# A change to a kernel

A Trainium2 kernel in raw Bass. Each change is traced through the code before it is run; then its result is given, and at the end why.

## The inputs

The reference program's inputs, by name, type and shape:

~~~text
L0_attn_x: float32 [2, 512, 256]
L0_attn_W_in: float32 [1312, 256]
L0_attn_conv_w: float32 [768, 4]
L0_attn_conv_b: float32 [768]
L0_attn_dt_bias: float32 [32]
L0_attn_A_log: float32 [32]
L0_attn_D: float32 [32]
L0_attn_norm_w: float32 [512]
L0_attn_W_out: float32 [256, 512]
L0_ffn_gate_w: float32 [256, 768]
L0_ffn_up_w: float32 [256, 768]
L0_ffn_down_w: float32 [768, 256]
L0_ffn_gate_scale: float32 [768]
L0_ffn_up_scale: float32 [768]
L0_ffn_down_scale: float32 [256]
~~~

## The kernel

This version passes the check below. Parts that the changes do not touch are left out, as marked.

~~~python
from contextlib import ExitStack
import concourse.bass as bass
from concourse import mybir
ALU = mybir.AluOpType
ACT = mybir.ActivationFunctionType
F32 = mybir.dt.float32
F32R = mybir.dt.float32r
BF16 = mybir.dt.bfloat16
U32 = mybir.dt.uint32
P = 128
LC = 64
NS = 128
HP = 16
LN_EPS = 1e-5
RMS_EPS = 1e-6
DT_MIN, DT_MAX = 0.001, 0.1
EXPONENT = 0x7F800000
E4M3_MIN_NORMAL = 2.0 ** -6
ROUND_TO_E4M3 = 1.5 * 2.0 ** 20
CONV_ORDER = (4, 5, 0, 1, 2, 3)
BANKS = [
    [("xn_0", 0), ("w_c0", 0), ("conv_3", 0), ("dtok", 1)] + [("xtok", n) for n in range(8)]
# ... lines 23 to 35 left out
def number_jobs():
    found = {}
    for k, users in enumerate(BANKS):
        before, fills = None, 0
        for job in users:
            fills += job[0] not in ("inter", "down")
            found[job] = k, before, fills
            before = job
    return found
def mamba_and_ffn_block(nc, x, w_in, conv_w, conv_b, dt_bias, a_log, d_skip, norm_w, w_out,
                        gate_w, up_w, down_w, gate_scale, up_scale, down_scale, out):
    NB, S, DIM = x.shape
    H = a_log.shape[0]
    HID = norm_w.shape[0]
    CONV = conv_w.shape[0]
    I = gate_w.shape[1]
    TAPS = conv_w.shape[1]
    NT = S // P
    NN = NB * NT
    NC = S // LC
    KT = DIM // P
    NM = HID // P
    NV = CONV // P
    NI = I // P
    NG = H // 2
    GM = NG // NM
    SH = S // 2
    NP = NI * 2 * NB
    Z_STEPS = (4, 5, 6, 7)
    BY_TANH = NP // 2
    JOB = number_jobs()
    with ExitStack() as ctx:
        def sb(name, shape, dt=F32):
            return ctx.enter_context(nc.sbuf_tensor(name, shape, dt))
        def sem(name):
            return ctx.enter_context(nc.semaphore(name))
        bank = [ctx.enter_context(nc.psum_tensor(f"bank{i}", [P, 512], F32)) for i in range(8)]
        cs_dram = nc.dram_tensor("cs_scratch", [NB, H, S], F32).ap()
        ident = sb("ident", [P, P])
# ... lines 75 to 78 left out
        ones = sb("ones", [P, 1])
        minus_half = sb("minus_half", [P, NT])
        convw = sb("convw", [P, NV, TAPS])
        convb = sb("convb", [P, NV])
        heads = sb("heads", [P, 4])
        dcol = sb("dcol", [P, NM])
        normw = sb("normw", [P, NM])
        gscale = sb("gscale", [P, NI])
        uscale = sb("uscale", [P, NI])
        dscale = sb("dscale", [P, DIM])
        half_gscale = sb("half_gscale", [P, NI])
        guscale = sb("guscale", [P, NI])
        w_hi = sb("w_hi", [P, KT, 2 * HID + 2 * NS + H], F32R)
        w_lo = sb("w_lo", [P, KT, 2 * HID + 2 * NS + H], F32R)
        woT = sb("woT", [P, NM, DIM])
        diag_d = sb("diag_d", [P, NM, P])
        gate_q = sb("gate_q", [P, KT, I], F32R)
        up_q = sb("up_q", [P, KT, I], F32R)
        down_q = sb("down_q", [P, NI, DIM], F32R)
        x_sb = sb("x_sb", [P, NN, DIM])
        stats = sb("stats", [P, NT, 6])
        meanvar = sb("meanvar", [P, NT, 2])
        var_eps = sb("var_eps", [P, NT])
        rstd = sb("rstd", [P, NT])
        shift = sb("shift", [P, NT])
        xn = sb("xn", [P, NT, DIM])
        xn_hi = sb("xn_hi", [P, NB, KT, S], F32R)
        xn_lo = sb("xn_lo", [P, NB, KT, S], F32R)
        xbc = sb("xbc", [P, NB, NV, S])
        sz = sb("sz", [P, NB, NM, S])
        dtA = sb("dtA", [P, S])
        csT = sb("csT", [H, S])
# ... lines 111 to 150 left out
        front_params_in, norm_w_in, d_skip_in, scales_in = (
            sem(n) for n in ("front_params_in", "norm_w_in", "d_skip_in", "scales_in"))
        ident_zero, ident_ready = sem("ident_zero"), sem("ident_ready")
        masks_step, masks_ready = sem("masks_step"), sem("masks_ready")
        zeros_ready, half_ready = sem("zeros_ready"), sem("half_ready")
        stats_done, meanvar_done, var_ready, rstd_ready, xn_ready = (
            sem(n) for n in ("stats_done", "meanvar_done", "var_ready", "rstd_ready", "xn_ready"))
        shift_ready = sem("shift_ready")
        w_hi_ready, w_lo_ready, wo_ready = sem("w_hi_ready"), sem("w_lo_ready"), sem("wo_ready")
        expo_step, magic_ready, added, ffn_q_ready = (
            sem("expo_step"), sem("magic_ready"), sem("added"), sem("ffn_q_ready"))
        xn_hi_ready, xn_lo_ready = sem("xn_hi_ready"), sem("xn_lo_ready")
        dt_exp, dt_ln, dt_clipped, da_ready = sem("dt_exp"), sem("dt_ln"), sem("dt_clipped"), sem("da_ready")
        a_exp, a_neg = sem("a_exp"), sem("a_neg")
        dtok_ready, dtok_step, da_split = sem("dtok_ready"), sem("dtok_step"), sem("da_split")
        csT_ready, cs_stored, decays_ready, cs_s_ready = (
            sem(n) for n in ("csT_ready", "cs_stored", "decays_ready", "cs_s_ready"))
        cs_spread = [sem(f"cs_spread{i}") for i in range(3)]
        tap_done, tap_step, conv_done, silu_done, sz_ready = (
            sem(n) for n in ("tap_done", "tap_step", "conv_done", "silu_done", "sz_ready"))
        cbm_ready, xdt_ready, xdiag_ready, xw_ready, btok_ready, diag_ready = (
            sem(n) for n in ("cbm_ready", "xdt_ready", "xdiag_ready", "xw_ready", "btok_ready", "diag_ready"))
        state_scaled, state_ready, inter_done, inter_zero, inter_ready = (
            sem(n) for n in ("state_scaled", "state_ready", "inter_done", "inter_zero", "inter_ready"))
        seg_ready, seg_capped, seg_exp, mix_ready = (
            sem("seg_ready"), sem("seg_capped"), sem("seg_exp"), sem("mix_ready"))
        half_scales_ready, scales_ready, tanh_applied = (
            sem(n) for n in ("half_scales_ready", "scales_ready", "tanh_applied"))
        gate_ready, fuse_ready, hi_ready, lo_ready, down_done = (
            sem(n) for n in ("gate_ready", "fuse_ready", "hi_ready", "lo_ready", "down_done"))
        y_ready, square_ready, sq2_ready, sqsum_ready = (
            sem(n) for n in ("y_ready", "square_ready", "sq2_ready", "sqsum_ready"))
        ms_ready, rrms_ready, ffn_out, ffn_added, res_ready, stored = (
            sem(n) for n in ("ms_ready", "rrms_ready", "ffn_out", "ffn_added", "res_ready", "stored"))
        def wait_filled(eng, name, n=0):
            k, _, fills = JOB[name, n]
            eng.wait_ge(full[k], fills)
            return bank[k]
        def bank_of(name, n=0):
            return bank[JOB[name, n][0]]
        def states_before(c):
            return c - c // NC
        def wait_states_made(eng, n):
            c = 2 * n + 1 if (2 * n + 1) % NC != NC - 1 else 2 * n
            eng.wait_ge(state_ready, states_before(c) + 1)
        def by_head(ap, shape):
            return ap.unsqueeze(2).broadcast_to(shape)
        def read_out(name, n):
            kind, _, i = name.rpartition("_")
            i = int(i) if i.isdigit() else 0
            return {
                "w": lambda: (w_lo_ready, 1 + ("b0", "b1", "a0", "a1", "c0", "c1").index(name[2:])),
                "wo": lambda: (wo_ready, 2 * i + 2),
                "xn": lambda: (xn_lo_ready, n * KT + i + 1),
                "dt": lambda: (dt_exp, n + 1),
                "conv": lambda: (conv_done, n * NV + CONV_ORDER.index(i) + 1),
                "dtok": lambda: (dtok_step, 3 * n + 2),
                "cs": lambda: (cs_s_ready, 4 * n + 4),
                "csT": lambda: (csT_ready, n + 1),
                "z": lambda: (sz_ready, n * NM + i + 1),
                "gu": lambda: (fuse_ready, n + 1),
                "down": lambda: (ffn_out, 2 * n + 2),
                "xtok": lambda: (xdt_ready, n + 1),
                "btcb": lambda: (cbm_ready, 4 * n + 4),
                "s": lambda: (state_ready, states_before(n) + 1),
                "inter": lambda: (inter_ready, n + 1),
                "y": lambda: (y_ready, n + 1),
                "out": lambda: (res_ready, n + 1),
            }[kind or name]()
        block = ctx.enter_context(nc.Block())
        @block.sync
        def _(sp):
            w_rows = w_in[0:10 * P, :].rearrange("(r p) k -> p r k", p=P)
            def load_x(h):
                b, half = divmod(h, 2)
                sp.dma_start(x_sb[:, 2 * h:2 * h + 2, :],
                             x[b, half * SH:(half + 1) * SH, :].rearrange("(t p) k -> p t k", p=P)).then_inc(x_in[h], 16)
            load_x(0)
            load_x(1)
            sp.dma_start(w_nat[:, 8:10, :], w_rows[:, 8:10, :]).then_inc(w_b_in, 16)
            sp.dma_start(w_dt_nat[0:H, :], w_in[10 * P:10 * P + H, :]).then_inc(w_b_in, 16)
            sp.dma_start(w_nat[:, 4:8, :], w_rows[:, 4:8, :]).then_inc(w_a_in, 16)
# ... lines 233 to 242 left out
            with nc.allow_non_contiguous_dma(reason="small parameters"):
                for m in range(NM):
                    sp.dma_start(dcol[:, m:m + 1], bass.AP(tensor=d_skip.tensor, offset=m * (P // HP),
                                                           ap=[[1, P // HP], [0, HP], [1, 1]])).then_inc(d_skip_in, 16)
                sp.dma_start(gscale[:, :], gate_scale.rearrange("(m p) -> p m", p=P)).then_inc(scales_in, 16)
                sp.dma_start(uscale[:, :], up_scale.rearrange("(m p) -> p m", p=P)).then_inc(scales_in, 16)
                sp.dma_start(dscale[:, :], down_scale.partition_broadcast(P)).then_inc(scales_in, 16)
            def store_cs(b):
                sp.wait_ge(csT_ready, b + 1)
                sp.dma_start(cs_dram[b], csT[:, :]).then_inc(cs_stored, 16)
# ... lines 253 to 267 left out
            def store(n):
                b, t = divmod(n, NT)
                sp.wait_ge(res_ready, n + 1)
                sp.dma_start(out[b, t * P:(t + 1) * P, :], x_sb[:, n, :]).then_inc(stored, 16)
# ... lines 272 to 279 left out
            for n in range(NN - 5, NN):
                store(n)
            sp.wait_ge(stored, 16 * NN)
        @block.gpsimd
        def _(pool):
            pool.memset(ident[:, :], 0.0).then_inc(ident_zero, 1)
            pool.memset(minus_half[:, :], -0.5).then_inc(half_ready, 1)
            pool.memset(tri[:, :], 1.0).then_inc(masks_step, 1)
# ... lines 288 to 297 left out
            def reciprocal_std(b):
                pool.wait_ge(var_ready, b + 1)
                pool.wait_ge(half_ready, 1)
                pool.tensor_tensor(rstd[:, :], var_eps[:, :], minus_half[:, :], ALU.pow).then_inc(rstd_ready, 1)
            def round_weights(i, nat, q, arrived):
                pool.wait_ge(magic_ready, i + 1)
                pool.wait_ge(arrived, 16)
                pool.tensor_tensor(nat, nat, magic[i % 2], ALU.add).then_inc(added, 1)
                pool.wait_ge(added, i + 1)
                pool.tensor_tensor(q[:, :, :].rearrange("p k i -> p (k i)"), nat, magic[i % 2],
                                   ALU.subtract).then_inc(ffn_q_ready, 1)
            def segments(n, parts=(0, 1)):
                b, t = divmod(n, NT)
                pool.wait_ge(cs_spread[n % 3], 32 * (n // 3 + 1))
                pool.wait_ge(cs_s_ready, 4 * (b + 1))
                for part in parts:
                    gs = slice(part * NG // 2, (part + 1) * NG // 2)
                    seg = mix[:, n % 3, gs, :].rearrange("p g (e l) -> p g e l", l=LC)
                    at_s = cs_s[:, b, gs, 2 * t:2 * t + 2]
                    pool.tensor_tensor(seg, at_s.unsqueeze(3).broadcast_to([P, NG // 2, 2, LC]), seg,
                                       ALU.subtract).then_inc(seg_ready, 1)
            def decayed_x(n):
                b, t = divmod(n, NT)
                pool.wait_ge(decays_ready, 3 * (b + 1))
                pool.wait_ge(xdt_ready, n + 1)
                if n >= 2:
                    wait_states_made(pool, n - 2)
                pool.tensor_tensor(xw[:, n % 2, :].rearrange("p (h q) -> p h q", q=HP),
                                   xdt[:, n % 2, :].rearrange("p (h q) -> p h q", q=HP),
                                   by_head(decay_out[:, b, t, :], [P, H, HP]), ALU.mult).then_inc(xw_ready, 1)
            def fuse_low(k):
                pool.wait_ge(hi_ready, k + 1)
                if k >= 3:
                    pool.wait_ge(down_done, k - 2)
                pool.tensor_tensor(fuse_lo[:, k % 3, :], fuse[:, k % 3, :], fuse_hi[:, k % 3, :].bitcast(F32),
                                   ALU.subtract).then_inc(lo_ready, 1)
            def add_ffn(n):
                pool.wait_ge(ffn_out, n + 1)
                pool.tensor_tensor(x_sb[:, n, :], x_sb[:, n, :], ffn[:, n % 2, :], ALU.add).then_inc(ffn_added, 1)
            def sum_squares(n):
                pool.wait_ge(square_ready, n + 1)
                pool.tensor_tensor(sq2[:, :, :], square[:, 0:2, :], square[:, 2:4, :], ALU.add).then_inc(sq2_ready, 1)
                pool.wait_ge(sq2_ready, n + 1)
                if n:
                    wait_filled(pool, "out", n - 1)
                pool.tensor_tensor(sqsum[:, :], sq2[:, 0, :], sq2[:, 1, :], ALU.add).then_inc(sqsum_ready, 1)
            def reciprocal_rms(n):
                pool.wait_ge(ms_ready, n + 1)
                pool.tensor_tensor(rrms[:, n % 2:n % 2 + 1], ms[:, n % 2:n % 2 + 1], minus_half[:, 0:1],
                                   ALU.pow).then_inc(rrms_ready, 1)
            def zero_inter(b):
                if b:
                    wait_filled(pool, "y", b * NT - 2)
                pool.memset(inter[0:LC, b * NT % 2, :], 0.0).then_inc(inter_zero, 1)
            reciprocal_std(0)
# ... lines 353 to 359 left out
            for j in range(NP // 2):
                fuse_low(j)
                if j == NI + 1:
                    add_ffn(0)
                    add_ffn(1)
                if j in (NI - 1, NI):
                    segments(0, (j - NI + 1,))
                if j == NI + 2:
                    decayed_x(0)
                if j in (NI + 3, NI + 4):
                    segments(1, (j - NI - 3,))
            fuse_low(NP // 2)
            fuse_low(NP // 2 + 1)
            for n in range(NN + 1):
                k = NP // 2 + 2 * n
                if 0 < n < NN:
                    sum_squares(n - 1)
                if n == 0:
                    decayed_x(1)
                if k + 2 < NP:
                    fuse_low(k + 2)
                if 0 < n < NN - 1:
                    decayed_x(n + 1)
                if n:
                    reciprocal_rms(n - 1)
                if k + 3 < NP:
                    fuse_low(k + 3)
                if n + 2 < NN:
                    segments(n + 2)
                if n == NT - 1:
                    zero_inter(1)
# ... lines 391 to 400 left out
        def _(pe):
            def claim(name, n=0):
                k, before, _ = JOB[name, n]
                if before:
                    pe.wait_ge(*read_out(*before))
                return bank[k]
            def fill(name, n=0):
                return full[JOB[name, n][0]]
            def turn(dst, src, n):
                return pe.transpose(dst, src, ident[0:n, 0:n])
            def turn_w_in(name, arrived, count, blocks):
                pe.wait_ge(arrived, count)
                for k in range(KT):
                    to = claim(f"{name}{k}")
                    for n, r in enumerate(blocks):
                        rows = P if r < 10 else H
                        src = w_nat[:, r, k * P:(k + 1) * P] if r < 10 else w_dt_nat[0:H, k * P:(k + 1) * P]
                        last = turn(to[:, n * P:n * P + rows], src, rows)
                    last.then_inc(fill(f"{name}{k}"), 1)
            def turn_w_out():
                pe.wait_ge(w_out_in, 16)
                for n in range(2):
                    to = claim(f"wo_{n}")
                    for i in range(2):
                        for r in range(2):
                            m = 2 * n + i
                            last = turn(to[:, i * DIM + r * P:i * DIM + (r + 1) * P],
                                        wo_nat[:, r, m * P:(m + 1) * P], P)
                    last.then_inc(fill(f"wo_{n}"), 1)
            def turn_xn(b):
                for k in range(KT):
                    to = claim(f"xn_{k}", b)
                    for t in range(NT):
                        pe.wait_ge(xn_ready, b * NT + t + 1)
                        last = turn(to[:, t * P:(t + 1) * P], xn[:, t, k * P:(k + 1) * P], P)
                    last.then_inc(fill(f"xn_{k}", b), 1)
            def in_projection(name, b, col):
                to = claim(name, b)
                ops = [(w, a, k) for w, a in ((w_hi, xn_hi), (w_lo, xn_hi), (w_hi, xn_lo)) for k in range(KT)]
                for n, (w, a, k) in enumerate(ops):
                    last = pe.matmul(to[:, :], w[:, k, col:col + P], a[:, b, k, :],
                                     start=(n == 0), stop=(n == len(ops) - 1))
                last.then_inc(fill(name, b), 1)
# ... lines 444 to 466 left out
            def turn_dt(b):
                to = claim("dtok", b)
                pe.wait_ge(da_ready, b + 1)
                for t in range(NT):
                    last = pe.transpose(to[:, t * 2 * H:(t + 1) * 2 * H], dtA[2 * H:4 * H, t * P:(t + 1) * P],
                                        ident[2 * H:4 * H, 2 * H:4 * H])
                last.then_inc(fill("dtok", b), 1)
            def gate_up(k):
                h, i = divmod(k, NI)
                b, half = divmod(h, 2)
                if k == 0:
                    pe.wait_ge(ffn_q_ready, 2)
                to = claim("gu", k)
                for at, q in ((0, gate_q), (SH, up_q)):
                    for n, (part, kt) in enumerate([(part, kt) for kt in range(KT) for part in (xn_hi, xn_lo)]):
                        last = pe.matmul(to[:, at:at + SH], q[:, kt, i * P:(i + 1) * P],
                                         part[:, b, kt, half * SH:(half + 1) * SH],
                                         start=(n == 0), stop=(n == 2 * KT - 1))
                last.then_inc(fill("gu", k), 1)
            def down(k):
                h, i = divmod(k, NI)
                to = claim("down", h) if i == 0 else bank_of("down", h)
                if k == 0:
                    pe.wait_ge(ffn_q_ready, 3)
                pe.wait_ge(lo_ready, k + 1)
                for t in range(2):
                    for part in (fuse_hi, fuse_lo):
                        last = pe.matmul(to[:, t * DIM:(t + 1) * DIM], part[:, k % 3, t * P:(t + 1) * P],
                                         down_q[:, i, :], start=(i == 0 and t == 0 and part is fuse_hi),
                                         stop=(i == NI - 1 and part is fuse_lo), skip_group_check=True)
                last.then_inc(down_done, 1)
            def turn_tokens(n):
                b, t = divmod(n, NT)
                cols = slice(t * P, (t + 1) * P)
                to = claim("xtok", n)
                for m in range(NM):
                    last = turn(to[:, m * P:(m + 1) * P], xbc[:, b, m, cols], P)
                last.then_inc(fill("xtok", n), 1)
                to = claim("btcb", n)
                turn(to[:, 0:P], xbc[:, b, 4, cols], P)
                pe.matmul(to[:, P:2 * P], xbc[:, b, 4, cols], xbc[:, b, 5, cols],
                          start=True, stop=True).then_inc(fill("btcb", n), 1)
            def chunk_state(c):
                n, e = divmod(c, 2)
                to = claim("s", c)
                if e == 0:
                    pe.wait_ge(btok_ready, 2 * n + 2)
                    pe.wait_ge(xw_ready, n + 1)
                pe.matmul(to[:, :], btok[:, n % 2, e, :], xw[:, n % 2, :], start=True,
                          stop=True).then_inc(fill("s", c), 1)
            def from_states(n):
                b, t = divmod(n, NT)
                to = claim("inter", n)
                for e in range(2):
                    if t or e:
                        c = 2 * n + e
                        pe.wait_ge(state_ready, states_before(c))
                        at = t * P + e * LC
                        pe.matmul(to[e * LC:(e + 1) * LC, :], xbc[:, b, 5, at:at + LC], state[:, c % 3, :],
                                  start=True, stop=True).then_inc(inter_done, 1)
            def within_chunks(n):
                b, t = divmod(n, NT)
                to = claim("y", n)
                if n == 0:
                    pe.wait_ge(diag_ready, NM)
                for m in range(NM):
                    pe.matmul(to[:, m * P:(m + 1) * P], diag_d[:, m, :], xbc[:, b, m, t * P:(t + 1) * P],
                              start=(m == 0), stop=False, skip_group_check=True)
                pe.wait_ge(xdiag_ready, 4 * n + 4)
                for m in range(NM):
                    if m % 2 == 0:
                        pe.wait_ge(mix_ready, 2 * n + m // 2 + 1)
                    for e in range(2):
                        for i in range(GM):
                            g = m * GM + i
                            at = m * P + e * LC
                            pe.matmul(to[32 * i:32 * (i + 1), at:at + LC],
                                      xdiag[:, n % 2, e, 32 * g:32 * (g + 1)],
                                      mix[:, n % 3, g, e * LC:(e + 1) * LC],
                                      start=False, stop=False, skip_group_check=True)
                pe.wait_ge(inter_ready, n + 1)
                for m in range(NM):
                    last = pe.matmul(to[:, m * P:(m + 1) * P], inter[:, n % 2, m * P:(m + 1) * P], ident[:, :],
                                     start=False, stop=True, is_transpose=True, skip_group_check=True)
                last.then_inc(fill("y", n), 1)
            def out_projection(n):
                b, t = divmod(n, NT)
                to = claim("out", n)
                if n == 0:
                    pe.wait_ge(wo_ready, NM)
                pe.wait_ge(y_ready, n + 1)
                for m in range(NM):
                    if n == NN - 1 and m == NM // 2:
                        sum_of_last_squares()
                    last = pe.matmul(to[:, 0:DIM], sz[:, b, m, t * P:(t + 1) * P], woT[:, m, :], start=(m == 0),
                                     stop=(m == NM - 1), skip_group_check=True)
                if n == NN - 1:
                    last.then_inc(fill("out", n), 1)
            def sum_of_last_squares():
                to = claim("squares", NN - 1)
                pe.wait_ge(square_ready, NN)
                for m in range(NM):
                    last = pe.matmul(to[:, DIM:DIM + 1], square[:, m, :], ones[:, :], start=(m == 0),
                                     stop=(m == NM - 1))
                last.then_inc(fill("squares", NN - 1), 1)
            def sum_of_squares(n):
                pe.wait_ge(sqsum_ready, n + 1)
                pe.matmul(bank_of("out", n)[:, DIM:DIM + 1], sqsum[:, :], ones[:, :], start=False, stop=True,
                          skip_group_check=True).then_inc(fill("out", n), 1)
            def convolved(n, b):
                i = CONV_ORDER[n]
                in_projection(f"conv_{i}", b, HID + i * P)
            def dt_projection(b):
                in_projection("dt", b, 2 * HID + 2 * NS + H - P)
# ... lines 581 to 653 left out
        def _(act):
# ... lines 655 to 662 left out
            def weights_high(name, col, width):
                for k in range(KT):
                    src = wait_filled(act, f"{name}{k}")
                    act.activation(w_hi[:, k, col:col + width], src[:, 0:width], ACT.Copy).then_inc(w_hi_ready, 1)
            def xn_high(b):
                for k in range(KT):
                    src = wait_filled(act, f"xn_{k}", b)
                    act.activation(xn_hi[:, b, k, :], src[:, :], ACT.Copy).then_inc(xn_hi_ready, 1)
            def layer_norm():
                act.wait_ge(shift_ready, 1)
                wait_filled(act, "xn_1", 0)
                for t in range(NT):
                    act.activation(xn[:, t, :], x_sb[:, NT + t, :], ACT.Identity, bias=shift[:, t:t + 1],
                                   scale=rstd[:, t:t + 1]).then_inc(xn_ready, 1)
            def softplus(b, between=lambda: None):
                src = wait_filled(act, "dt", b)
                if b:
                    wait_filled(act, "dtok", b - 1)
                act.activation(dtA[3 * H:4 * H, :], src[3 * H:4 * H, :], ACT.Exp,
                               bias=heads[3 * H:4 * H, 0:1]).then_inc(dt_exp, 1)
                between()
                act.wait_ge(dt_exp, b + 1)
                act.activation(dtA[3 * H:4 * H, :], dtA[3 * H:4 * H, :], ACT.Ln, bias=1.0).then_inc(dt_ln, 1)
            def last_tap(n, b):
                i = CONV_ORDER[n]
                src = wait_filled(act, f"conv_{i}", b)
                if b and n == 0:
                    act.wait_ge(ffn_q_ready, 2)
                act.activation(xbc[:, b, i, :], src[:, :], ACT.Identity, bias=convb[:, i:i + 1],
                               scale=convw[:, i, TAPS - 1:TAPS]).then_inc(tap_done, 1)
            def w_out_normed():
                act.wait_ge(norm_w_in, 16)
                for m in range(NM):
                    src = wait_filled(act, f"wo_{m // 2}")
                    act.activation(woT[:, m, :], src[:, (m % 2) * DIM:(m % 2 + 1) * DIM], ACT.Copy,
                                   scale=normw[:, m:m + 1]).then_inc(wo_ready, 1)
            def diagonals():
                act.wait_ge(d_skip_in, 16 * NM)
                for m in range(NM):
                    act.activation(diag_d[:, m, :], ident[:, :], ACT.Copy, scale=dcol[:, m:m + 1]).then_inc(diag_ready, 1)
            def cs_by_head(b):
                src = wait_filled(act, "csT", b)
                if b:
                    act.wait_ge(cs_stored, 16 * b)
                act.activation(csT[:, :], src[0:H, :], ACT.Copy).then_inc(csT_ready, 1)
            def decays(b):
                src = wait_filled(act, "cs", b)
                act.activation(decay_in[:, b, :, :], src[:, 0:P].rearrange("p (t h) -> p t h", h=H),
                               ACT.Exp).then_inc(decays_ready, 1)
                act.activation(decay_out[:, b, :, :], src[:, P:2 * P].rearrange("p (t h) -> p t h", h=H),
                               ACT.Exp).then_inc(decays_ready, 1)
                act.activation(decay_all[:, b, :, :], src[:, 2 * P:4 * P].rearrange("p (c h) -> p c h", h=H),
                               ACT.Exp).then_inc(decays_ready, 1)
            def silu_conv(n, b):
                i = CONV_ORDER[n]
                act.wait_ge(conv_done, b * NV + n + 1)
                act.activation(xbc[:, b, i, :], xbc[:, b, i, :], ACT.Silu).then_inc(silu_done, 1)
            def silu_z(i, b):
                src = wait_filled(act, f"z_{i}", b)
                if b and i == 0:
                    act.wait_ge(ffn_q_ready, 3)
                act.activation(sz[:, b, i, :], src[:, :], ACT.Silu).then_inc(sz_ready, 1)
            def gate(k):
                i = k % NI
# ... lines 727 to 729 left out
                if k < BY_TANH:
                    act.activation(fuse[:, k % 3, :], src[:, 0:SH], ACT.Silu,
                                   scale=gscale[:, i:i + 1]).then_inc(gate_ready, 1)
                else:
                    if k == BY_TANH:
                        act.wait_ge(half_scales_ready, 1)
                    act.activation(fuse[:, k % 3, :], src[:, 0:SH], ACT.Tanh,
                                   scale=half_gscale[:, i:i + 1]).then_inc(gate_ready, 1)
            def fuse_high(k):
                act.wait_ge(fuse_ready, k + 1)
                if k >= 3:
                    act.wait_ge(down_done, k - 2)
                act.activation(fuse_hi[:, k % 3, :], fuse[:, k % 3, :], ACT.Copy).then_inc(hi_ready, 1)
            def b_tokens(n):
                src = wait_filled(act, "btcb", n)
                act.wait_ge(zeros_ready, 2)
                if n >= 2:
                    wait_states_made(act, n - 2)
                for e in range(2):
                    rows = slice(e * LC, (e + 1) * LC)
                    act.activation(btok[rows, n % 2, e, :], src[rows, 0:P], ACT.Copy).then_inc(btok_ready, 1)
            def spread_x(n):
                act.wait_ge(xdt_ready, n + 1)
                act.wait_ge(zeros_ready, 2)
                if n >= 2:
                    wait_filled(act, "y", n - 2)
                pick = lambda ap: ap.rearrange("p (g j q) -> p g j q", j=2, q=HP)
                for e in range(2):
                    for j in range(2):
                        act.activation(pick(xdiag[j * LC:(j + 1) * LC, n % 2, e, :])[:, :, j, :],
                                       pick(xdt[e * LC:(e + 1) * LC, n % 2, :])[:, :, j, :],
                                       ACT.Copy).then_inc(xdiag_ready, 1)
            def cap_segments(n, part):
                seg = mix[:, n % 3, part * NG // 2:(part + 1) * NG // 2, :]
                act.wait_ge(seg_ready, 2 * n + part + 1)
                act.activation(seg, seg, ACT.Relu).then_inc(seg_capped, 1)
            def exp_segments(n, part):
                seg = mix[:, n % 3, part * NG // 2:(part + 1) * NG // 2, :]
                act.wait_ge(seg_capped, 2 * n + part + 1)
                act.activation(seg, seg, ACT.Exp, scale=-1.0).then_inc(seg_exp, 1)
            def squares(n):
                b, t = divmod(n, NT)
                act.wait_ge(y_ready, n + 1)
                if n:
                    act.wait_ge(sq2_ready, n)
                act.activation(square[:, :, :], sz[:, b, :, t * P:(t + 1) * P], ACT.Square).then_inc(square_ready, 1)
            weights_high("w_b", HID + 512, 2 * P + H)
            xn_high(0)
# ... lines 778 to 809 left out
            for j in range(NP // 2):
                if j:
                    gate(j + 2)
                if j + 2 < NV:
                    last_tap(j + 2, 1)
                elif j in Z_STEPS:
                    silu_z(Z_STEPS.index(j), 1)
                if j == NP // 2 - 2:
                    cap_segments(0, 0)
                if j == NP // 2 - 1:
                    exp_segments(0, 0)
                if j:
                    fuse_high(j + 2)
                if 0 < j <= NV - NM:
                    silu_conv(NM + j - 1, 0)
                if NM <= j < NM + NV:
                    silu_conv(j - NM, 1)
                if j == NM:
                    diagonals()
                if j == NV:
                    b_tokens(0)
            for n in range(NN):
                k = NP // 2 + 2 * n
                if n:
                    squares(n - 1)
                if k + 2 < NP:
                    gate(k + 2)
                if n == 0:
                    cs_by_head(1)
                    decays(1)
                    cap_segments(0, 1)
                    exp_segments(0, 1)
                if n + 1 < NN:
                    b_tokens(n + 1)
                if k + 2 < NP:
# ... lines 845 to 861 left out
        def _(dve):
            def masks():
                dve.wait_ge(masks_step, 5)
                dve.memset(whole[0:LC, 0, :], 1.0).then_inc(masks_ready, 1)
                dve.memset(whole[LC:P, 1, :], 1.0).then_inc(masks_ready, 1)
                dve.memset(tri[0:LC, LC:P], 0.0).then_inc(masks_ready, 1)
                dve.memset(suffix[LC:P, 0:LC], 0.0).then_inc(masks_ready, 1)
                for e in range(2):
                    dve.tensor_copy(causal[e * LC:(e + 1) * LC, :],
                                    tri[e * LC:(e + 1) * LC, e * LC:(e + 1) * LC]).then_inc(masks_ready, 1)
                dve.memset(ones[:, :], 1.0).then_inc(masks_ready, 1)
            def layer_norm_stats(b):
# ... lines 874 to 882 left out
                dve.wait_ge(meanvar_done, NT * (b + 1))
                dve.tensor_scalar(var_eps[:, :], meanvar[:, :, 1], LN_EPS, None, ALU.add).then_inc(var_ready, 1)
            def layer_norm(b):
                dve.wait_ge(rstd_ready, b + 1)
                if b:
                    wait_filled(dve, "xn_1", b - 1)
                for t in range(NT):
                    dve.tensor_scalar(xn[:, t, :], x_sb[:, b * NT + t, :], meanvar[:, t, 0:1], rstd[:, t:t + 1],
                                      ALU.subtract, ALU.mult).then_inc(xn_ready, 1)
            def minus_mean(b):
                dve.wait_ge(rstd_ready, b + 1)
                dve.scalar_tensor_tensor(out=shift[:, :], in0=meanvar[:, :, 0], scalar=-1.0, in1=rstd[:, :],
                                         op0=ALU.mult, op1=ALU.mult).then_inc(shift_ready, 1)
            def weights_low(name, n, col, width):
                for k in range(KT):
                    src = wait_filled(dve, f"{name}{k}")
                    dve.wait_ge(w_hi_ready, n + k + 1)
                    dve.tensor_tensor(w_lo[:, k, col:col + width], src[:, 0:width],
                                      w_hi[:, k, col:col + width].bitcast(F32),
                                      ALU.subtract).then_inc(w_lo_ready, 1)
            def magic_numbers(i, nat, arrived):
                dve.wait_ge(arrived, 16)
                if i >= 2:
                    dve.wait_ge(ffn_q_ready, i - 1)
                dve.tensor_scalar(magic[i % 2].bitcast(U32), nat.bitcast(U32), EXPONENT, None,
                                  ALU.bitwise_and).then_inc(expo_step, 1)
                dve.wait_ge(expo_step, i + 1)
                dve.tensor_scalar(magic[i % 2], magic[i % 2], E4M3_MIN_NORMAL, ROUND_TO_E4M3, ALU.max,
                                  ALU.mult).then_inc(magic_ready, 1)
            def xn_low(b):
                for k in range(KT):
                    src = wait_filled(dve, f"xn_{k}", b)
                    dve.wait_ge(xn_hi_ready, b * KT + k + 1)
                    dve.tensor_tensor(xn_lo[:, b, k, :], src[:, :], xn_hi[:, b, k, :].bitcast(F32),
                                      ALU.subtract).then_inc(xn_lo_ready, 1)
            def time_steps(b):
                dve.wait_ge(dt_ln, b + 1)
                dt = dtA[3 * H:4 * H, :]
                dve.tensor_scalar(dt, dt, DT_MIN, DT_MAX, ALU.max, ALU.min).then_inc(dt_clipped, 1)
                dve.wait_ge(dt_clipped, b + 1)
                dve.tensor_scalar(dtA[2 * H:3 * H, :], dt, heads[3 * H:4 * H, 3:4], None,
                                  ALU.mult).then_inc(da_ready, 1)
            def other_taps(*ns, b):
                for k in range(1, TAPS):
                    for at, n in enumerate(ns):
# ... lines 928 to 934 left out
                        dve.scalar_tensor_tensor(out=xbc[:, b, i, k:S], in0=src[:, 0:S - k],
                                                 scalar=convw[:, i, TAPS - 1 - k:TAPS - k], in1=xbc[:, b, i, k:S],
                                                 op0=ALU.mult, op1=ALU.add).then_inc(done, 1)
            def split_da(b):
                src = wait_filled(dve, "dtok", b)[:, 0:NT * 2 * H].rearrange("p (t h) -> p t h", h=2 * H)
# ... lines 940 to 950 left out
            def chunk_sums(b):
                src = bank_of("cs", b)
                dve.wait_ge(decays_ready, 3 * (b + 1))
                for j in range(2):
                    for e in range(2):
                        rows = slice(e * LC, (e + 1) * LC)
                        pick = lambda ap: ap.rearrange("p t (g j) -> p t g j", j=2)[:, :, :, j]
                        dve.tensor_copy(
                            cs_s[j * LC:(j + 1) * LC, b, :, e:NC:2].rearrange("p g t -> p t g"),
                            pick(src[rows, 0:P].rearrange("p (t h) -> p t h", t=NT))).then_inc(cs_s_ready, 1)
            def x_times_dt(n):
                b, t = divmod(n, NT)
                src = wait_filled(dve, "xtok", n)
                dve.wait_ge(dtok_ready, b + 1)
                if n >= 2:
                    dve.wait_ge(xdiag_ready, 4 * n - 4)
                    dve.wait_ge(xw_ready, n - 1)
                dve.tensor_tensor(xdt[:, n % 2, :].rearrange("p (h q) -> p h q", q=HP),
                                  src[:, :].rearrange("p (h q) -> p h q", q=HP),
                                  by_head(dtok[:, b, t, :], [P, H, HP]), ALU.mult).then_inc(xdt_ready, 1)
            def masked_cb(n):
                dve.wait_ge(masks_ready, 7)
                dve.wait_ge(btok_ready, 2 * n + 2)
                src = bank_of("btcb", n)
                for e in range(2):
                    rows = slice(e * LC, (e + 1) * LC)
                    for j in range(2):
                        dve.tensor_tensor(cbm[j * LC:(j + 1) * LC, n % 2, e, :],
                                          src[rows, P + e * LC:P + (e + 1) * LC], causal[rows, :],
                                          ALU.mult).then_inc(cbm_ready, 1)
            def next_state(c):
                first = c % NC == 0
# ... lines 983 to 990 left out
                else:
                    dve.wait_ge(state_ready, n)
                    dve.tensor_tensor(new.rearrange("p (h q) -> p h q", q=HP),
                                      state[:, c % 3, :].rearrange("p (h q) -> p h q", q=HP),
                                      by_head(decay_all[:, b, c % NC, :], [P, H, HP]), ALU.mult).then_inc(state_scaled, 1)
                    dve.wait_ge(state_scaled, n - b)
                    dve.tensor_tensor(new, new, src[:, :], ALU.add).then_inc(state_ready, 1)
            def scale_inter(n):
                b, t = divmod(n, NT)
                if n >= 2:
                    wait_filled(dve, "y", n - 2)
                if t == 0:
                    dve.wait_ge(inter_zero, b + 1)
                dve.wait_ge(inter_done, states_before(2 * n + 1))
                rows = slice(LC if t == 0 else 0, P)
                count = P - rows.start
                src = bank_of("inter", n)
                dve.tensor_tensor(inter[rows, n % 2, :].rearrange("p (h q) -> p h q", q=HP),
                                  src[rows, :].rearrange("p (h q) -> p h q", q=HP),
                                  by_head(decay_in[rows, b, t, :], [count, H, HP]), ALU.mult).then_inc(inter_ready, 1)
            def ffn_scales():
                dve.wait_ge(scales_in, 3 * 16)
                dve.tensor_scalar(half_gscale[:, :], gscale[:, :], 0.5, None, ALU.mult).then_inc(half_scales_ready, 1)
                dve.wait_ge(half_scales_ready, 1)
                dve.tensor_tensor(guscale[:, :], half_gscale[:, :], uscale[:, :], ALU.mult).then_inc(scales_ready, 1)
            def fuse_up(k):
                src = bank_of("gu", k)
                scale = uscale
                dve.wait_ge(gate_ready, k + 1)
                if k >= BY_TANH:
                    scale = guscale
                    dve.scalar_tensor_tensor(out=fuse[:, k % 3, :], in0=fuse[:, k % 3, :], scalar=1.0,
                                             in1=src[:, 0:SH], op0=ALU.add, op1=ALU.mult).then_inc(tanh_applied, 1)
                    dve.wait_ge(tanh_applied, k - BY_TANH + 1)
                    dve.wait_ge(scales_ready, 1)
                dve.scalar_tensor_tensor(out=fuse[:, k % 3, :], in0=src[:, SH:2 * SH], scalar=scale[:, k % NI:k % NI + 1],
                                         in1=fuse[:, k % 3, :], op0=ALU.mult, op1=ALU.mult).then_inc(fuse_ready, 1)
            def spread_x(n):
                dve.wait_ge(xdt_ready, n + 1)
                dve.wait_ge(zeros_ready, 2)
                pick = lambda ap: ap.rearrange("p (g j q) -> p g j q", j=2, q=HP)
                for e in range(2):
                    for j in range(2):
                        dve.tensor_copy(pick(xdiag[j * LC:(j + 1) * LC, n % 2, e, :])[:, :, j, :],
                                        pick(xdt[e * LC:(e + 1) * LC, n % 2, :])[:, :, j, :]).then_inc(xdiag_ready, 1)
            def mix_tile(n, part):
                if part == 0:
                    dve.wait_ge(cbm_ready, 4 * n + 4)
                dve.wait_ge(seg_exp, 2 * n + part + 1)
                seg = mix[:, n % 3, part * NG // 2:(part + 1) * NG // 2, :]
                cb = cbm[:, n % 2, :, :].rearrange("p e l -> p (e l)")
                dve.tensor_tensor(seg, seg, cb.unsqueeze(1).broadcast_to([P, NG // 2, P]),
                                  ALU.mult).then_inc(mix_ready, 1)
            def gated(n):
                b, t = divmod(n, NT)
                cols = slice(t * P, (t + 1) * P)
                src = wait_filled(dve, "y", n)
                dve.wait_ge(sz_ready, NM * (b + 1))
                dve.tensor_tensor(sz[:, b, :, cols], src[:, :].rearrange("p (m l) -> p m l", m=NM), sz[:, b, :, cols],
                                  ALU.mult).then_inc(y_ready, 1)
            def ffn_result(h):
                src = wait_filled_down(h)
                for t in range(2):
                    n = 2 * h + t
                    if n >= 2:
                        dve.wait_ge(ffn_added, n - 1)
                    dve.tensor_tensor(ffn[:, n % 2, :], src[:, t * DIM:(t + 1) * DIM], dscale[:, :],
                                      ALU.mult).then_inc(ffn_out, 1)
            def wait_filled_down(h):
                dve.wait_ge(down_done, NI * (h + 1))
                return bank_of("down", h)
            def mean_square(n):
                src = wait_filled(dve, "out" if n < NN - 1 else "squares", n)
                if n >= 2:
                    dve.wait_ge(rrms_ready, n - 1)
                dve.tensor_scalar(ms[:, n % 2:n % 2 + 1], src[:, DIM:DIM + 1], 1.0 / HID, RMS_EPS, ALU.mult,
                                  ALU.add).then_inc(ms_ready, 1)
            def result(n):
                dve.wait_ge(rrms_ready, n + 1)
                dve.wait_ge(ffn_added, n + 1)
                src = wait_filled(dve, "out", n)
                dve.scalar_tensor_tensor(out=x_sb[:, n, :], in0=src[:, 0:DIM], scalar=rrms[:, n % 2:n % 2 + 1],
                                         in1=x_sb[:, n, :], op0=ALU.mult, op1=ALU.add).then_inc(res_ready, 1)
            layer_norm_stats(0)
            layer_norm(0)
# ... lines 1076 to 1079 left out
            dve.tensor_scalar(heads[3 * H:4 * H, 3:4], heads[3 * H:4 * H, 2:3], -1.0, None,
                              ALU.mult).then_inc(a_neg, 1)
            magic_numbers(0, gate_nat, gate_in)
            weights_low("w_a", 2, HID, 512)
# ... lines 1084 to 1106 left out
                    ffn_result(0)
                if j:
                    fuse_up(j + 2)
                if j + 2 < NV:
                    other_taps(j + 2, b=1)
                if j == NM:
                    split_da(1)
                if j == NV:
                    x_times_dt(0)
                    masked_cb(0)
                if j == NV + 1:
                    spread_x(0)
            for n in range(NN):
                k = NP // 2 + 2 * n
                if n:
                    gated(n - 1)
                    mix_tile(n, 0)
                if n == 0:
                    ffn_result(1)
                next_state(2 * n)
                if n in (3, 6):
                    ffn_result(n // 3 + 1)
                if k + 2 < NP:
                    fuse_up(k + 2)
                if n == 0:
                    mix_tile(0, 0)
                    chunk_sums(1)
                    scale_inter(0)
                    mix_tile(0, 1)
                if n + 1 < NN:
                    x_times_dt(n + 1)
                    masked_cb(n + 1)
                if n:
                    mix_tile(n, 1)
                if n % NT < NT - 1:
                    next_state(2 * n + 1)
                if n:
                    mean_square(n - 1)
                if k + 3 < NP:
                    fuse_up(k + 3)
                if n:
                    scale_inter(n)
                    result(n - 1)
            gated(NN - 1)
            mean_square(NN - 1)
            result(NN - 1)
_INS = ['L0_attn_x', 'L0_attn_W_in', 'L0_attn_conv_w', 'L0_attn_conv_b', 'L0_attn_dt_bias', 'L0_attn_A_log',
        'L0_attn_D', 'L0_attn_norm_w', 'L0_attn_W_out', 'L0_ffn_gate_w', 'L0_ffn_up_w', 'L0_ffn_down_w',
        'L0_ffn_gate_scale', 'L0_ffn_up_scale', 'L0_ffn_down_scale']
def kernel(**inputs):
    import numpy as _np
    import concourse.bacc as _bacc
    from concourse import mybir as _mybir
    from concourse.bass_utils import run_bass_kernel_spmd as _run
    nc = _bacc.Bacc("TRN2", target_bir_lowering=False, num_devices=1)
    arrays, args = {}, []
    for name in _INS:
        a = _np.ascontiguousarray(inputs[name])
        arrays[f"in_{name}"] = a
        args.append(nc.dram_tensor(f"in_{name}", a.shape, _mybir.dt.from_np(a.dtype), kind="ExternalInput").ap())
    shape = inputs['L0_attn_x'].shape
    args.append(nc.dram_tensor("out_0", shape, _mybir.dt.float32, kind="ExternalOutput").ap())
# ... lines 1169 to 1172 left out
~~~

## The check

Each version is built for the chip and then run in the instruction-level simulator with its race detector on. The run must end, and the outputs must be finite and agree with the reference within bounds. A version can fail by a data race, a semaphore race, a deadlock, NaN or inf, wrong values, a read of memory that it has not written, or a refusal by the build. The simulator fills memory that was never written with NaN and refuses most reads of bytes that still belong to an earlier tile.

## Change 1, to the kernel above

~~~diff
--- before.py
+++ after.py
@@ -91,7 +91,7 @@
         w_hi = sb("w_hi", [P, KT, 2 * HID + 2 * NS + H], F32R)
         w_lo = sb("w_lo", [P, KT, 2 * HID + 2 * NS + H], F32R)
         woT = sb("woT", [P, NM, DIM])
-        diag_d = sb("diag_d", [P, NM, P])
+        skipped = sb("skipped", [P, 2, NM, P])
         gate_q = sb("gate_q", [P, KT, I], F32R)
         up_q = sb("up_q", [P, KT, I], F32R)
         down_q = sb("down_q", [P, NI, DIM], F32R)
@@ -168,8 +168,8 @@
         cs_spread = [sem(f"cs_spread{i}") for i in range(3)]
         tap_done, tap_step, conv_done, silu_done, sz_ready = (
             sem(n) for n in ("tap_done", "tap_step", "conv_done", "silu_done", "sz_ready"))
-        cbm_ready, xdt_ready, xdiag_ready, xw_ready, btok_ready, diag_ready = (
-            sem(n) for n in ("cbm_ready", "xdt_ready", "xdiag_ready", "xw_ready", "btok_ready", "diag_ready"))
+        cbm_ready, xdt_ready, xdiag_ready, xw_ready, btok_ready, skip_added = (
+            sem(n) for n in ("cbm_ready", "xdt_ready", "xdiag_ready", "xw_ready", "btok_ready", "skip_added"))
         state_scaled, state_ready, inter_done, inter_zero, inter_ready = (
             sem(n) for n in ("state_scaled", "state_ready", "inter_done", "inter_zero", "inter_ready"))
         seg_ready, seg_capped, seg_exp, mix_ready = (
@@ -214,7 +214,7 @@
                 "btcb": lambda: (cbm_ready, 4 * n + 4),
                 "s": lambda: (state_ready, states_before(n) + 1),
                 "inter": lambda: (inter_ready, n + 1),
-                "y": lambda: (y_ready, n + 1),
+                "y": lambda: (skip_added, NM * (n + 1)),
                 "out": lambda: (res_ready, n + 1),
             }[kind or name]()
         block = ctx.enter_context(nc.Block())
@@ -334,6 +334,13 @@
             def add_ffn(n):
                 pool.wait_ge(ffn_out, n + 1)
                 pool.tensor_tensor(x_sb[:, n, :], x_sb[:, n, :], ffn[:, n % 2, :], ALU.add).then_inc(ffn_added, 1)
+            def gated(n):
+                b, t = divmod(n, NT)
+                cols = slice(t * P, (t + 1) * P)
+                pool.wait_ge(skip_added, NM * (n + 1))
+                pool.wait_ge(sz_ready, NM * (b + 1))
+                pool.tensor_tensor(sz[:, b, :, cols], skipped[:, n % 2, :, :], sz[:, b, :, cols],
+                                   ALU.mult).then_inc(y_ready, 1)
             def sum_squares(n):
                 pool.wait_ge(square_ready, n + 1)
                 pool.tensor_tensor(sq2[:, :, :], square[:, 0:2, :], square[:, 2:4, :], ALU.add).then_inc(sq2_ready, 1)
@@ -372,6 +379,8 @@
             fuse_low(NP // 2 + 1)
             for n in range(NN + 1):
                 k = NP // 2 + 2 * n
+                if n:
+                    gated(n - 1)
                 if 0 < n < NN:
                     sum_squares(n - 1)
                 if n == 0:
@@ -527,11 +536,6 @@
             def within_chunks(n):
                 b, t = divmod(n, NT)
                 to = claim("y", n)
-                if n == 0:
-                    pe.wait_ge(diag_ready, NM)
-                for m in range(NM):
-                    pe.matmul(to[:, m * P:(m + 1) * P], diag_d[:, m, :], xbc[:, b, m, t * P:(t + 1) * P],
-                              start=(m == 0), stop=False, skip_group_check=True)
                 pe.wait_ge(xdiag_ready, 4 * n + 4)
                 for m in range(NM):
                     if m % 2 == 0:
@@ -543,7 +547,7 @@
                             pe.matmul(to[32 * i:32 * (i + 1), at:at + LC],
                                       xdiag[:, n % 2, e, 32 * g:32 * (g + 1)],
                                       mix[:, n % 3, g, e * LC:(e + 1) * LC],
-                                      start=False, stop=False, skip_group_check=True)
+                                      start=(m == 0 and e == 0), stop=False, skip_group_check=True)
                 pe.wait_ge(inter_ready, n + 1)
                 for m in range(NM):
                     last = pe.matmul(to[:, m * P:(m + 1) * P], inter[:, n % 2, m * P:(m + 1) * P], ident[:, :],
@@ -696,10 +700,6 @@
                     src = wait_filled(act, f"wo_{m // 2}")
                     act.activation(woT[:, m, :], src[:, (m % 2) * DIM:(m % 2 + 1) * DIM], ACT.Copy,
                                    scale=normw[:, m:m + 1]).then_inc(wo_ready, 1)
-            def diagonals():
-                act.wait_ge(d_skip_in, 16 * NM)
-                for m in range(NM):
-                    act.activation(diag_d[:, m, :], ident[:, :], ACT.Copy, scale=dcol[:, m:m + 1]).then_inc(diag_ready, 1)
             def cs_by_head(b):
                 src = wait_filled(act, "csT", b)
                 if b:
@@ -824,8 +824,6 @@
                     silu_conv(NM + j - 1, 0)
                 if NM <= j < NM + NV:
                     silu_conv(j - NM, 1)
-                if j == NM:
-                    diagonals()
                 if j == NV:
                     b_tokens(0)
             for n in range(NN):
@@ -1041,13 +1039,16 @@
                 cb = cbm[:, n % 2, :, :].rearrange("p e l -> p (e l)")
                 dve.tensor_tensor(seg, seg, cb.unsqueeze(1).broadcast_to([P, NG // 2, P]),
                                   ALU.mult).then_inc(mix_ready, 1)
-            def gated(n):
+            def add_skip(n):
                 b, t = divmod(n, NT)
                 cols = slice(t * P, (t + 1) * P)
                 src = wait_filled(dve, "y", n)
-                dve.wait_ge(sz_ready, NM * (b + 1))
-                dve.tensor_tensor(sz[:, b, :, cols], src[:, :].rearrange("p (m l) -> p m l", m=NM), sz[:, b, :, cols],
-                                  ALU.mult).then_inc(y_ready, 1)
+                if n >= 2:
+                    dve.wait_ge(y_ready, n - 1)
+                for m in range(NM):
+                    dve.scalar_tensor_tensor(out=skipped[:, n % 2, m, :], in0=xbc[:, b, m, cols],
+                                             scalar=dcol[:, m:m + 1], in1=src[:, m * P:(m + 1) * P],
+                                             op0=ALU.mult, op1=ALU.add).then_inc(skip_added, 1)
             def ffn_result(h):
                 src = wait_filled_down(h)
                 for t in range(2):
@@ -1119,7 +1120,7 @@
             for n in range(NN):
                 k = NP // 2 + 2 * n
                 if n:
-                    gated(n - 1)
+                    add_skip(n - 1)
                     mix_tile(n, 0)
                 if n == 0:
                     ffn_result(1)
@@ -1147,7 +1148,7 @@
                 if n:
                     scale_inter(n)
                     result(n - 1)
-            gated(NN - 1)
+            add_skip(NN - 1)
             mean_square(NN - 1)
             result(NN - 1)
 _INS = ['L0_attn_x', 'L0_attn_W_in', 'L0_attn_conv_w', 'L0_attn_conv_b', 'L0_attn_dt_bias', 'L0_attn_A_log',
~~~

### Trace

1. The diff, hunk by hunk.
- `diag_d` [P, NM, P] becomes `skipped` [P, 2, NM, P] in SBUF.
- Semaphore `diag_ready` becomes `skip_added`.
- `read_out("y")` changes from `(y_ready, n + 1)` to `(skip_added, NM * (n + 1))`.
- The pool gains `gated(n)`, which reads `skipped` and `sz`, writes `sz` and increments `y_ready`. It is called first in loop trips 1 to NN.
- `within_chunks` loses the D-skip matmuls and the `diag_ready` wait. `start` becomes `(m == 0 and e == 0)` on the mix matmuls.
- The ACT function `diagonals` and its call go, and `act.wait_ge(d_skip_in, 16 * NM)` goes with them.
- DVE `gated` becomes `add_skip`, which reads `xbc`, `dcol` and the y bank, writes `skipped` and increments `skip_added` NM times per tile.
- The two DVE calls are renamed.

2. Sizes. `sz[:, b, :, cols]` has NM blocks, and each y bank holds 512 fp32 columns, so NM = 4 and HID = 512. With HP = 16, H = 32, so NG = 16 and GM = 4. `diag_d` took 4·128·4 = 2048 bytes per partition and `skipped` takes 4096. Growth is 2 KiB. The total cannot be formed, because most allocations after `csT` are left out.

3. PSUM start flags. Could the four starts clear each other's bits? For m = 0, e = 0 the loop runs i = 0..3, and the outputs are `to[32 * i:32 * (i + 1), 0:64]`, one partition quadrant each. The Trainium skill's PSUM page says a first matmul clears the bits of the whole 2 KiB bank, but only on the quadrants it writes. So i = 0 clears partitions 0-31, and i = 3 clears 96-127. Then e = 1 writes columns 64:128 with bits clear and overwrites. m = 1, e = 0 writes columns 128:192 and overwrites likewise; m = 3, e = 1 writes 448:512. Each quadrant and column range is written once by the mix matmuls, and every column is covered. The inter transposes then add with `start=False` on set bits; they are fp32, so the bits and the add behave as they did behind the diagonal matmuls. The sum is intra + inter, and D·x is added afterwards. Nothing is lost.

4. Arithmetic of `add_skip`. For m, `in0=xbc[:, b, m, cols]` times `dcol[:, m:m + 1]` plus `src[:, m * P:(m + 1) * P]`. The old product was diag(dcol)ᵀ @ xbc, the same per-partition scale. Values agree if `dcol` holds its data. The operands are two tensors, one in SBUF and one in PSUM, plus an SBUF pointer scalar. All start at partition 0 and the output is fp32 SBUF, so the DVE form is legal: only one tensor input is in PSUM.

5. Pool `gated`. Both inputs and the output are SBUF (`skipped`, `sz`), so the rule that GpSimd cannot touch PSUM is kept. Shapes are [P, 4, 128] on all three. The in-place write has identical input and output patterns.

6. Counts on `skip_added`. Tile 0: DVE makes 4 increments, and the pool waits for 4. Tile 3: the pool waits for 16, after four tiles of 4. Tile NN - 1: 4·NN. The bank's next claimant waits for the same number through `read_out`, so it starts only after the four PSUM reads complete. All increments come from DVE in queue order.

7. Slots of `skipped`. Tile 2 reuses slot 0. `if n >= 2: dve.wait_ge(y_ready, n - 1)` gives `y_ready` ≥ 1, which is pool `gated(0)` complete. For n = 3 it is ≥ 2, slot 1 after `gated(1)`. Closed.

8. Order on `sz`. `gated` waits for `sz_ready` at NM·(b + 1), so the SiLU writes are complete. `out_projection` and ACT `squares` wait on `y_ready`, which now comes from the pool when its write has landed. No printed reader uses the old DVE order: `result` reads the out bank and `x_sb`.

9. Does the new pool position make a cycle? Pool trip n begins with `gated(n - 1)`, which needs `add_skip(n - 1)`, at the head of DVE trip n. Trip n = 1: DVE needs the y fill of tile 0, which needs both parts of `mix_tile(0, ·)` and `scale_inter(0)`; all are in DVE trip 0. `segments(0)`, `decayed_x(0)` and `decayed_x(1)` were issued by the pool by trip 0. The pool previously stopped at the same point: `sum_squares(n - 1)` waits for `square_ready`, which needs `y_ready`. Trip n = 4: DVE trip 3 ends with `result(2)`, needing `reciprocal_rms(2)` of pool trip 3, earlier than pool trip 4. `add_skip(3)` waits for `y_ready` ≥ 2, from pool trip 2. The last trip n = NN: `gated(NN - 1)` follows DVE's final `add_skip(NN - 1)`; then `reciprocal_rms(NN - 1)` waits for `mean_square(NN - 1)`, which DVE issues after `add_skip`. `result(NN - 1)` comes last. No cycle appears in printed lines.

10. Who orders DVE's new read of `xbc`? DVE did not read the SiLU output before. `add_skip(n)` waits for the y fill, and PE issued the `turn_tokens(n)` chain earlier: `x_times_dt(n)` on DVE itself waits for the xtok fill, made from transposes of `xbc[:, b, m, cols]` for every m < NM. Those transposes need the SiLU complete, though the `silu_done` wait stands in left-out PE lines. The order is inherited through PE.

11. Who orders DVE's read of `dcol`? The writer is the sync engine: NM = 4 DMAs into `dcol[:, m:m + 1]`, each `.then_inc(d_skip_in, 16)`. The only printed wait was `act.wait_ge(d_skip_in, 16 * NM)` in `diagonals`, and the diff deletes it. `add_skip` waits for the y fill and, from n = 2, for `y_ready`; neither comes from that DMA. Could another wait cover it? The old chain was d_skip_in → ACT → `diag_ready` → PE; both links are gone, and the PE no longer reads `diag_d`.

12. Does another DMA wait cover it indirectly? `ffn_scales` on DVE waits for `scales_in` at 48, from DMAs issued after the four on the same sync queue. The Trainium skill's DMA page says completion is not FIFO per issuing engine: a later k = 1 DMA's full count says nothing of an earlier k = 16 DMA's other 15 engines. So `scales_in` orders `dcol` only on the SDMA engines that both sets of DMAs use, which is not worked out here. DVE lines 1076-1079 and 1084-1106 are left out, but their unchanged code likely had no `dcol` read to guard, since the only printed reader was `diagonals`. The printed lines leave no wait on `d_skip_in`.

13. Effect. By the time tile 0 reaches `add_skip(0)` the small DMAs have very probably landed in time, so NaN or wrong values are less likely than the race report itself. The detector needs an ordering edge, and no wait on `d_skip_in` gives one between the four DMA writes to `dcol` and the DVE scalar reads.

14. Weighing. Flags, counts, slots, operands and queue order hold. The one fault is the `d_skip_in` wait lost with `diagonals`, present on every schedule. The forecast is a data race on `dcol` in SBUF; unwritten data is a distant second.

Verdict before the run: it fails with a data race (chance of passing: 5 in 100).

### Result

The version failed with a semaphore race.

~~~text
SemaphoreRace: The program ends on core 0 but no engine of the core is ordered after these semaphore increments. Wait for each on core 0 before the program ends (a plain Pool drain also waits for Pool's own DMAs):
  semaphore $121 d_skip_in: SP (I-64) (incremented it to 16), SP (I-65) (incremented it to 32), SP (I-66) (incremented it to 48), SP (I-67) (incremented it to 64)
~~~

## Trying a fix

Step 11 found the lost wait. The message counts the four SP increments of `d_skip_in`, 16 to 64, with no engine ordered after them at the end. DVE, whose scalar operand reads `dcol`, can wait for `16 * NM` = 64 before `add_skip(0)`.

~~~diff
--- before.py
+++ after.py
@@ -1044,4 +1044,6 @@
                 cols = slice(t * P, (t + 1) * P)
                 src = wait_filled(dve, "y", n)
+                if n == 0:
+                    dve.wait_ge(d_skip_in, 16 * NM)
                 if n >= 2:
                     dve.wait_ge(y_ready, n - 1)
~~~

The wait orders DVE after all four DMAs, before its first read of `dcol`; DVE's queue carries that to later tiles, and the increments are consumed before the end. The DMAs' issue needs nothing from `add_skip`, as far as the printed lines show, so no cycle is expected. What remains is a second fault that the report hid: the quadrant-wise start flags or the moved `sz` write could still give wrong values, though their counts hold. Chance of passing: 88 in 100.

The patched version passed the check.

The pass confirms that with DVE ordered after all four increments, neither a race nor wrong values are reported; the patched version was not run on a chip. The patch cures the fault: the wait orders DVE after the four increments before the program ends and keeps the whole change. By the printed lines the wait could also stand before DVE's `for n in range(NN)` loop; that version was not run.

## Why change 1 failed

The rule comes from the message: each DMA's semaphore increment needs an engine ordered after it before the program ends. Before the change, `act.wait_ge(d_skip_in, 16 * NM)` supplied that.

By the Trainium skill's DMA page only the full completion count shows that data has landed.

The trace in hindsight. Steps 11 and 12 reached the lost wait. Step 13 looked only for an edge between the DMA writes and the DVE reads, without asking what becomes of increments that nobody waits for. Step 14 then went wrong on the class: it forecast a data race on `dcol`, and the report was a semaphore race.

The printed code showed the gap: `d_skip_in` keeps its `.then_inc(d_skip_in, 16)`, run NM times, and no printed `wait_ge`, while `scales_in` has `dve.wait_ge(scales_in, 3 * 16)` and the stores end in `sp.wait_ge(stored, 16 * NN)`. Nothing else orders an engine after these DMA increments, so the checker reports them apart from any race on the data. The message reports no `dcol` read. The trace named no second fault, and the patched version's pass reports none.

To carry over. When a change deletes a block that held the only wait on a DMA semaphore, move that wait to the new reader of the data, or to an engine whose later work that reader waits for. Also check that the remaining waits cover every DMA increment, since this checker rejects DMA increments that no engine is ordered after at the end of the program.
